# A change to a kernel

A Trainium2 kernel in Tile for eight cores. Each change is traced through the code before it is run; then its result is given, and at the end why.

## The inputs

From the reference program:

~~~python
kernel_name = 'mk_xattn_ffn_d1_seqx_r4_bb3585'
~~~

The reference program's inputs, by name, type and shape, before any split over the cores:

~~~text
x: bfloat16 [8, 256, 512]
ctx_2048: bfloat16 [8, 256, 512]
L0_xattn_ssm_kernel: bfloat16 [32, 512]
L0_xattn_D: bfloat16 [32]
L0_ffn_gate_w: bfloat16 [16, 512]
L0_ffn_w_gate: bfloat16 [16, 512, 352]
L0_ffn_w_up: bfloat16 [16, 512, 352]
L0_ffn_w_down: bfloat16 [16, 352, 512]
L0_ffn_sw_gate: bfloat16 [512, 704]
L0_ffn_sw_up: bfloat16 [512, 704]
L0_ffn_sw_down: bfloat16 [704, 512]
~~~

## The kernel

This version passes the check below. Lines that stand in the diff are not repeated here, as marked.

~~~python
import concourse.bass as bass
from concourse import mybir
from concourse.libnrt import PhysicalAddress, get_dma_mask_from_physical, logical_to_physical_core_id
from concourse.masks import make_identity
BF = mybir.dt.bfloat16
F32 = mybir.dt.float32
I32 = mybir.dt.int32
OP = mybir.AluOpType
AF = mybir.ActivationFunctionType
AX = mybir.AxisListType
G = [list(range(8))]
def input_shard_spec():
    c = ("core_a", "core_b", "hbm")
    return {
        "x": (None, c, None),
        "ctx_2048": (None, c, None),
        "L0_xattn_ssm_kernel": (c, None),
        "L0_xattn_D": (c,),
        "L0_ffn_w_gate": (c, None, None),
        "L0_ffn_w_up": (c, None, None),
        "L0_ffn_w_down": (c, None, None),
    }
def _view(ap, off, dims):
    return bass.AP(ap.tensor, ap.offset + off, [list(ap.ap[0])] + [list(d) for d in dims])
# ... lines 25 to 59 stand in the diff
        wg = sb.tile([128, 2, 4, 352], BF, name="wg")
        wu = sb.tile([128, 2, 4, 352], BF, name="wu")
        wd = sb.tile([128, 2, 3, 512], BF, name="wd")
        with tc.issue_after(wload.ins):
            nc.sync.dma_start(out=swg[:], in_=ins["L0_ffn_sw_gate"][:, :].rearrange("(c p) i -> p c i", p=128))
            nc.sync.dma_start(out=swu[:], in_=ins["L0_ffn_sw_up"][:, :].rearrange("(c p) i -> p c i", p=128))
            nc.sync.dma_start(out=swd[:, 0:5, :], in_=ins["L0_ffn_sw_down"][0:640, :].rearrange("(c p) h -> p c h", p=128))
            nc.sync.dma_start(out=swd[0:64, 5, :], in_=ins["L0_ffn_sw_down"][640:704, :])
            for e in (1, 0):
                nc.sync.dma_start(out=wg[:, e], in_=ins["L0_ffn_w_gate"][e].rearrange("(c p) i -> p c i", p=128))
# ... lines 70 to 179 stand in the diff
                y = bank([128, 320])
                for mb in range(lb + 1):
                    T.matmul(y[:], W[:, h, (lb - mb) * 128:(lb - mb + 1) * 128],
                             kv[:, mb].rearrange("p (b h) d i -> p b h (d i)", h=4)[:, :, h],
                             start=(mb == 0), stop=(mb == lb))
                S.copy(ysb[:, :, h, :], y[:].rearrange("p (b f) -> p b f", b=8))
            yv = ysb[:].rearrange("p b h (d i) -> p (b h) d i", d=5)
            z1 = sb.tile([128, 32, 5, 8], BF, name="z1", bufs=2)
            z2 = sb.tile([128, 32, 3, 8], BF, name="z2", bufs=2)
            V.tensor_tensor(z1[:], yv, bcast(q0, lb, 5), op=OP.mult)
            V.tensor_tensor(z2[:, :, 0:3:2, :], yv[:, :, 1:4:2, :], window(q1, lb, 0, 2), op=OP.mult)
            V.tensor_tensor(z2[:, :, 1, :], yv[:, :, 2, :], _view(q0[:, lb], 2, [[12, 32], [1, 8]]), op=OP.mult)
            ot = bank([128, 32, 8])
            for k in range(2):
                T.matmul(ot[:, 16 * k:16 * k + 16, :], x[:, k, lb * 128:(lb + 1) * 128], ident[:], start=(k == 0), stop=False, skip_group_check=True)
            for d in range(5):
                T.matmul(ot[:, :, d:8], ident[:], z1[:, :, d, 0:8 - d], start=False, stop=False, skip_group_check=True)
                if d:
                    T.matmul(ot[:, :, 0:d], ident[:], z1[:, :, d, 8 - d:8], start=False, stop=False, skip_group_check=True)
# ... lines 199 to 333 stand in the diff
        for j in range(2):
            T.matmul(wep[:, j], E[0:16, j], wt[:], start=True, stop=True)
        wsel = sb.tile([128, 4, 16], F32, name="wsel")
# ... lines 337 to 345 stand in the diff
        V.tensor_scalar(tz[:], wt[:, 0], 0.0, 16384.0, op0=OP.is_equal, op1=OP.mult)
        rw = sb.tile([16, 16, 16], BF, name="rw")
        V.tensor_tensor(rw[:], _view(tz[:], 0, [[0, 16], [1, 16]]), _view(hmask[0:16], 0, [[1, 16], [0, 16]]), op=OP.mult)
        rp = bank([128, 256])
        T.matmul(rp[:], ones[0:32, :], rsel[:], start=True, stop=False)
        T.matmul(rp[:], ones[0:16, :], rw[:], start=False, stop=True)
# ... lines 352 to 372 stand in the diff
                glu(mid, blk, 128 if blk < 2 else 96, wg[:, e], wu[:, e], lambda c: xgT[:, c, e], blk * 128)
            for hf in range(2):
                d = bank([128, 512])
                for blk in range(3):
                    n = 128 if blk < 2 else 96
                    T.matmul(d[:], mid[0:n, blk, hf * 128:(hf + 1) * 128], wd[0:n, e, blk], start=(blk == 0), stop=(blk == 2))
                wc = wcol[:, hf, e:e + 1]
                if e == 1:
                    S.activation(eo[:, e, hf], d[:], AF.Copy, scale=wc)
                else:
                    m = bank([128, 512])
                    for sbk in range(2):
                        T.matmul(m[:], dup[:, sbk, hf * 128:(hf + 1) * 128], eo[:, 1, sbk], start=(sbk == 0), stop=(sbk == 1))
                    ms = sb.tile([128, 512], F32, name="ms", bufs=2)
                    S.copy(ms[:], m[:])
                    V.scalar_tensor_tensor(eo[:, e, hf], d[:], wc, ms[:], op0=OP.mult, op1=OP.add)
                sc = P.indirect_dma_start(out=ypart[:, :], out_offset=bass.IndirectOffsetOnAxis(ap=sidi[:, hf, e:e + 1], axis=0),
                                          in_=eo[:, e, hf], in_offset=None, bounds_check=2047, oob_is_err=False)
# ... lines 391 to 420 stand in the diff
~~~

## The check

Each version is built for the chip and then run in the instruction-level simulator with its race detector on. The run must end, and the outputs must be finite and agree with the reference within bounds. A version can fail by a data race, a semaphore race, a deadlock, NaN or inf, wrong values, a read of memory that it has not written, or a refusal by the build. The simulator fills memory that was never written with NaN and refuses most reads of bytes that still belong to an earlier tile. Tile gives a tile its slot at its first write; tiles of one tag take their slots in the order in which the code first writes them, while other ready work may be reordered; a deadlock over slots is found when the kernel is built.

## Change 1, to the kernel above

~~~diff
--- before.py
+++ after.py
@@ -25,35 +25,48 @@
 def kernel(tc, ins, outs):
     nc = tc.nc
     out = outs[0]
-    x_d, c_d = ins["x"], ins["ctx_2048"]
-    agbuf = nc.dram_tensor("agbuf", [2048, 512], BF)
+    x_d, c_d, ker = ins["x"], ins["ctx_2048"], ins["L0_xattn_ssm_kernel"]
+    ROW = 258
+    agbuf = nc.dram_tensor("agbuf", [2048, ROW], F32)
     ypart = nc.dram_tensor("ypart", [2048, 512], BF)
-    kp = nc.dram_tensor("kp", [4, 640], BF)
+    kp = nc.dram_tensor("kp", [4, 256], BF)
     V, S, P, T = nc.vector, nc.scalar, nc.gpsimd, nc.tensor
     with tc.sbuf_pool(name="sb", bufs=1) as sb, tc.psum_pool(name="ps", bufs=1) as pp:
         def bank(shape, dt=F32):
             return pp.tile(shape, dt, name="bank", tag="bank", bufs=6)
         ctx = sb.tile([128, 2, 512], BF, name="ctx")
         x = sb.tile([128, 2, 512], BF, name="x")
-        kpad = sb.tile([4, 640], BF, name="kpad")
-        kin = sb.tile([4, 512], BF, name="kin")
-        dcol = sb.tile([4, 1], BF, name="dcol")
+        kz = sb.tile([4, 128], BF, name="kz")
+        db = sb.tile([128, 4], BF, name="db")
+        W = sb.tile([128, 4, 512], BF, name="W")
+        gw = sb.tile([16, 512], BF, name="gw")
+        wz = sb.tile([128, 512], BF, name="wz")
         flat = lambda d: d[:, :, :].rearrange("b c l -> (b c) l").rearrange("(k p) l -> p k l", p=128)
-        nc.sync.dma_start(out=kin[:], in_=ins["L0_xattn_ssm_kernel"][:, :])
-        nc.scalar.dma_start(out=dcol[:], in_=ins["L0_xattn_D"][:].unsqueeze(1))
+        kpa, kera = kp[:, :], ker[:, :]
+        V.memset(kz[:], 0.0)
+        V.memset(wz[:], 0.0)
+        nc.sync.dma_start(out=kp[:, 128:256], in_=ker[:, 0:128])
+        nc.scalar.dma_start(out=kp[:, 0:128], in_=kz[:])
         nc.sync.dma_start(out=ctx[:], in_=flat(c_d))
         nc.scalar.dma_start(out=x[:], in_=flat(x_d))
-        gw = sb.tile([16, 512], BF, name="gw")
+        nc.sync.dma_start(out=W[:, :, 0:128], in_=bass.AP(kpa.tensor, 1, [[1, 128], [256, 4], [1, 128]]))
+        dda = ins["L0_xattn_D"][:]
+        nc.scalar.dma_start(out=db[:], in_=bass.AP(dda.tensor, dda.offset, [[0, 128], [1, 4]]))
+        wload = nc.sync.dma_start(out=W[:, :, 128:512], in_=bass.AP(kera.tensor, kera.offset + 1, [[1, 128], [512, 4], [1, 384]]))
         nc.scalar.dma_start(out=gw[:], in_=ins["L0_ffn_gate_w"][:, :])
-        V.memset(kpad[:], 0.0)
-        V.tensor_copy(kpad[:, 128:640], kin[:])
-        V.tensor_add(kpad[:, 128:129], kin[:, 0:1], dcol[:])
-        nc.sync.dma_start(out=kp[:, :], in_=kpad[:])
-        W = sb.tile([128, 4, 512], BF, name="W")
-        kpa = kp[:, :]
-        wload = nc.sync.dma_start(out=W[:], in_=bass.AP(kpa.tensor, 1, [[1, 128], [640, 4], [1, 512]]))
+        def warm(n, src, rhs):
+            t = bank([128, 512])
+            for _ in range(n):
+                T.matmul(t[:], src, rhs, start=True, stop=True, skip_group_check=True)
+        warm(9, wz[:, 0:128], wz[:])
         ident = sb.tile([128, 128], BF, name="ident")
         make_identity(nc, ident[:])
+        ones = sb.tile([128, 128], BF, name="ones")
+        P.memset(ones[:], 1.0)
+        anti = sb.tile([128, 128], BF, name="anti")
+        P.affine_select(out=anti[:], in_=ones[:], pattern=[[1, 128]], compare_op=OP.is_equal, fill=0.0, base=-127, channel_multiplier=1)
+        DJ = sb.tile([128, 4, 128], BF, name="DJ")
+        P.tensor_tensor(DJ[:], _view(anti[:], 0, [[0, 4], [1, 128]]), _view(db[:], 0, [[1, 4], [0, 128]]), op=OP.mult)
         swg = sb.tile([128, 4, 704], BF, name="swg")
         swu = sb.tile([128, 4, 704], BF, name="swu")
         swd = sb.tile([128, 6, 512], BF, name="swd")
@@ -70,110 +83,74 @@
                 nc.sync.dma_start(out=wu[:, e], in_=ins["L0_ffn_w_up"][e].rearrange("(c p) i -> p c i", p=128))
                 nc.sync.dma_start(out=wd[:, e, 0:2], in_=ins["L0_ffn_w_down"][e, 0:256, :].rearrange("(c p) h -> p c h", p=128))
                 nc.sync.dma_start(out=wd[0:96, e, 2], in_=ins["L0_ffn_w_down"][e, 256:352, :])
-        def iota(name, parts, pattern, base, cm, dt=F32):
-            n = 1
-            for _, c in pattern:
-                n *= c
-            t = sb.tile([parts, n], dt, name=name)
-            P.iota(t[:], pattern=pattern, base=base, channel_multiplier=cm, allow_small_or_imprecise_dtypes=True)
-            return t
-        iota16 = iota("iota16", 128, [[1, 16], [0, 32]], 0, 0, BF)
-        iota16x = iota("iota16x", 128, [[16, 16], [0, 32]], -4096, 0, BF)
-        tvh = iota("tvh", 128, [[256, 8], [128, 2], [0, 2]], 0, 0, BF)
-        pcol = iota("pcol", 128, [[0, 1]], 0, 1)
-        lov = iota("lov", 128, [[-1, 16]], 16, 1, I32)
-        ev0 = iota("ev0", 32, [[1, 8], [0, 16]], 0, -1)
-        hv = iota("hv", 32, [[1, 16]], 0, -1)
-        ones = sb.tile([128, 128], BF, name="ones")
-        Tlt = sb.tile([128, 128], BF, name="Tlt")
-        Bm = sb.tile([128, 128], BF, name="Bm")
-        AmB = sb.tile([128, 128], BF, name="AmB")
-        P.memset(ones[:], 1.0)
-        v4 = lambda t: t[:].rearrange("p (a b) -> p a b", a=4)
-        P.affine_select(out=v4(Tlt), in_=v4(ones), pattern=[[32, 4], [0, 32]], compare_op=OP.is_gt, fill=0.0, base=0, channel_multiplier=-1)
-        P.affine_select(out=v4(Bm), in_=v4(ones), pattern=[[-32, 4], [0, 32]], compare_op=OP.is_ge, fill=0.0, base=0, channel_multiplier=1)
-        P.affine_select(out=v4(Bm), in_=v4(Bm), pattern=[[32, 4], [0, 32]], compare_op=OP.is_ge, fill=0.0, base=31, channel_multiplier=-1)
-        P.affine_select(out=AmB[:], in_=Bm[:], pattern=[[-1, 128]], compare_op=OP.is_ge, fill=0.0, base=0, channel_multiplier=1)
-        P.tensor_scalar(AmB[:], AmB[:], -1.0, None, op0=OP.mult)
-        I4k = sb.tile([128, 128], BF, name="I4k")
-        V.tensor_scalar(I4k[:], ident[:], -4096.0, None, op0=OP.mult)
-        lomask = sb.tile([128, 16], F32, name="lomask")
-        V.tensor_scalar(lov[:], lov[:], 15, None, op0=OP.bitwise_and)
-        V.tensor_scalar(lomask[:], lov[:], 0.0, None, op0=OP.is_equal)
-        E = sb.tile([32, 2, 128], BF, name="E")
-        etmp = sb.tile([32, 128], BF, name="etmp")
-        for hf in range(2):
-            V.tensor_scalar(E[:, hf], ev0[:], float(-8 * hf), None, op0=OP.is_equal)
-            V.tensor_scalar(etmp[:], ev0[:], float(-8 * hf - 16), None, op0=OP.is_equal)
-            V.tensor_add(E[:, hf], E[:, hf], etmp[:])
-        hmask = sb.tile([32, 16], F32, name="hmask")
-        htmp = sb.tile([32, 16], F32, name="htmp")
-        V.tensor_scalar(hmask[:], hv[:], 0.0, None, op0=OP.is_equal)
-        V.tensor_scalar(htmp[:], hv[:], -16.0, None, op0=OP.is_equal)
-        V.tensor_add(hmask[:], hmask[:], htmp[:])
-        rgate = sb.tile([128, 4, 8], F32, name="rgate")
-        V.memset(rgate[:], 1.0)
-        V.memset(rgate[:, :, 0:1], 0.0)
-        zer = sb.tile([128, 2048], BF, name="zer")
-        P.memset(zer[:], 0.0)
-        every = sb.tile([128, 8, 2, 512], BF, name="every")
-        P.memset(every[:], 0.0)
-        gs = sb.tile([16, 1], F32, name="gs")
-        gc = sb.tile([16, 512], BF, name="gc")
-        V.tensor_reduce(gs[:], gw[:], axis=AX.X, op=OP.add)
-        V.tensor_scalar(gs[:], gs[:], 1.0 / 512, None, op0=OP.mult)
-        V.tensor_scalar(gc[:], gw[:], gs[:], None, op0=OP.subtract)
-        gwp = bank([128, 4, 16], BF)
-        for c in range(4):
-            T.transpose(gwp[:, c], gc[:, c * 128:(c + 1) * 128], ident[0:16, 0:16])
-        gwT = sb.tile([128, 4, 16], BF, name="gwT")
-        V.tensor_copy(gwT[:], gwp[:])
         mhalf = sb.tile([128, 2], F32, name="mhalf")
         V.memset(mhalf[:], -0.5)
-        def layernorm(dst, src, nm, stat_src=None):
-            st = sb.tile([128, 2, 6], F32, name=nm + "st")
-            mv = sb.tile([128, 2, 2], F32, name=nm + "mv")
-            rs = sb.tile([128, 2], F32, name=nm + "rs")
-            for k in range(2):
-                V.bn_stats(st[:, k], (stat_src or src)[:, k])
-                V.bn_aggr(mv[:, k], st[:, k])
-            V.tensor_scalar(rs[:], mv[:, :, 1], 1e-5, None, op0=OP.add)
-            P.tensor_tensor(rs[:], rs[:], mhalf[:], op=OP.pow)
-            for k in range(2):
-                V.tensor_scalar(dst[:, k], src[:, k], mv[:, k, 0:1], rs[:, k:k + 1], op0=OP.subtract, op1=OP.mult)
-            return rs
-        def transposed(src):
-            t = bank([128, 4, 256], BF)
-            for lb in range(4):
-                for k in range(2):
-                    T.transpose(t[:, lb, k * 128:(k + 1) * 128], src[:, k, lb * 128:(lb + 1) * 128], ident[:])
-            return t
         def extended(src, nm):
-            ps = transposed(src)
-            pv = ps[:].rearrange("p l (g i) -> p l g i", i=8)
             e0 = sb.tile([128, 4, 32, 12], BF, name=nm + "e0")
             e1 = sb.tile([128, 4, 32, 12], BF, name=nm + "e1")
-            S.copy(e0[:, :, :, 0:8], pv)
-            V.tensor_copy(e0[:, :, :, 8:12], pv[:, :, :, 0:4])
-            V.tensor_copy(e1[:, :, :, 0:7], pv[:, :, :, 1:8])
-            S.copy(e1[:, :, :, 7:10], pv[:, :, :, 0:3])
+            for hb in range(2):
+                t = bank([128, 2, 256], BF)
+                for lb in range(2):
+                    for k in range(2):
+                        T.transpose(t[:, lb, k * 128:(k + 1) * 128], src[:, k, (2 * hb + lb) * 128:(2 * hb + lb + 1) * 128], ident[:])
+                pv = t[:].rearrange("p l (g i) -> p l g i", i=8)
+                sl = slice(2 * hb, 2 * hb + 2)
+                S.copy(e0[:, sl, :, 0:8], pv)
+                V.tensor_copy(e1[:, sl, :, 0:7], pv[:, :, :, 1:8])
+                V.tensor_copy(e0[:, sl, :, 8:12], pv[:, :, :, 0:4])
+                S.copy(e1[:, sl, :, 7:10], pv[:, :, :, 0:3])
             return e0, e1
-        ctxr = sb.tile([128, 2, 512], BF, name="ctxr")
-        V.tensor_copy(ctxr[:].rearrange("p k (b l) -> p (k b) l", l=128), _view(ctx[:], 127, [[128, 8], [-1, 128]]))
-        k0, k1 = extended(ctxr, "k")
-        q = sb.tile([128, 2, 512], BF, name="q")
-        layernorm(q, x, "ln1")
-        q0, q1 = extended(q, "q")
         def window(t, blk, d0, nd):
             return _view(t[:, blk], d0, [[12, 32], [2, nd], [1, 8]])
         def bcast(t, blk, nd):
             return _view(t[:, blk], 0, [[12, 32], [0, nd], [1, 8]])
+        ctxr = sb.tile([128, 2, 512], BF, name="ctxr")
+        V.tensor_copy(ctxr[:].rearrange("p k (b l) -> p (k b) l", l=128), _view(ctx[:], 127, [[128, 8], [-1, 128]]))
+        k0, k1 = extended(ctxr, "k")
         kv = sb.tile([128, 4, 32, 5, 8], BF, name="kv")
-        for mb in range(4):
+        def products(mb):
             eng = P if mb == 3 else V
-            eng.tensor_tensor(kv[:, mb, :, 0:5:2, :], bcast(k0, mb, 3), window(k0, mb, 0, 3), op=OP.mult)
-            eng.tensor_tensor(kv[:, mb, :, 1:5:2, :], bcast(k0, mb, 2), window(k1, mb, 0, 2), op=OP.mult)
+            o = eng.tensor_tensor(kv[:, mb, :, 0:5:2, :], bcast(k0, mb, 3), window(k0, mb, 0, 3), op=OP.mult)
+            return eng.tensor_tensor(kv[:, mb, :, 1:5:2, :], bcast(k0, mb, 2), window(k1, mb, 0, 2), op=OP.mult)
+        products(0)
+        V.tensor_tensor(W[:, :, 0:128], W[:, :, 0:128], DJ[:], op=OP.add)
+        q = sb.tile([128, 2, 512], BF, name="q")
+        st = sb.tile([128, 2, 6], F32, name="ln1st")
+        mv = sb.tile([128, 2, 2], F32, name="ln1mv")
+        rs = sb.tile([128, 2], F32, name="ln1rs")
+        for k in range(2):
+            V.bn_stats(st[:, k], x[:, k])
+            V.bn_aggr(mv[:, k], st[:, k])
+        V.tensor_scalar(rs[:], mv[:, :, 1], 1e-5, None, op0=OP.add)
+        P.tensor_tensor(rs[:], rs[:], mhalf[:], op=OP.pow)
+        for k in range(2):
+            V.tensor_scalar(q[:, k], x[:, k], mv[:, k, 0:1], rs[:, k:k + 1], op0=OP.subtract, op1=OP.mult)
+        q0, q1 = extended(q, "q")
+        products(1)
+        products(2)
+        kv3 = products(3)
+        gs = sb.tile([16, 1], F32, name="gs")
+        gc = sb.tile([16, 512], BF, name="gc")
+        gwT = sb.tile([128, 4, 16], BF, name="gwT")
+        rcv = sb.tile([128, 8, 2, 2], BF, name="rcv")
+        rcw = sb.tile([128, 8, 2, 2], BF, name="rcw")
+        snd = sb.tile([128, 8, 2, 2], BF, name="snd")
+        snw = sb.tile([128, 8, 2, 2], BF, name="snw")
         x2T = sb.tile([128, 4, 256], BF, name="x2T")
+        x2 = sb.tile([128, 2, 512], BF, name="x2")
+        stat = sb.tile([128, 2, 2], F32, name="stat")
+        st2 = sb.tile([128, 2, 2, 6], F32, name="ln2st")
+        mv2 = sb.tile([128, 2, 2], F32, name="ln2mv")
+        rs2 = sb.tile([128, 2], F32, name="ln2rs")
+        fin = [pp.tile([128, 512], F32, name="fin%d" % k) for k in range(2)]
+        lgp = bank([128, 2, 16])
+        m8 = sb.tile([128, 2, 8], F32, name="m8")
+        perm = lambda t: t[:].rearrange("p k (s e) -> p s k e", e=2)
+        f2 = lambda t: t[:].rearrange("p r k e -> p r (k e)")
+        agv = agbuf[:, :].rearrange("(r k p) h -> p r k h", p=128, k=2)
+        cc1 = tc.collective(replica_groups=G, shared_outs=[rcv[:], agbuf[:, :], rcw[:]], sems=5)
+        cc = cc1.__enter__()
+        incs = [None] * 5
         for lb in range(4):
             ysb = sb.tile([128, 8, 4, 40], BF, name="ysb", bufs=2)
             for h in range(4):
@@ -199,135 +176,182 @@
             for d in range(3):
                 T.matmul(ot[:], ident[:], z2[:, :, d, :], start=False, stop=(d == 2), skip_group_check=True)
             S.copy(x2T[:, lb], ot[:].rearrange("p g j -> p (g j)"))
-        lgp = bank([128, 2, 16])
-        for k in range(2):
-            for c in range(4):
-                T.matmul(lgp[:, k], x2T[:, c, k * 128:(k + 1) * 128], gwT[:, c], start=(c == 0), stop=(c == 3))
-        lg = sb.tile([128, 2, 16], F32, name="lg")
-        V.tensor_copy(lg[:], lgp[:])
-        m8 = sb.tile([128, 2, 8], F32, name="m8")
-        for k in range(2):
-            V.max(m8[:, k], lg[:, k])
-        snd = sb.tile([128, 8, 2, 2], BF, name="snd")
-        snw = sb.tile([128, 8, 2, 2], BF, name="snw")
-        rcv = sb.tile([128, 8, 2, 2], BF, name="rcv")
-        rcw = sb.tile([128, 8, 2, 2], BF, name="rcw")
-        perm = lambda t: t[:].rearrange("p k (s e) -> p s k e", e=2)
-        f2 = lambda t: t[:].rearrange("p r k e -> p r (k e)")
-        V.tensor_tensor(snd[:], perm(lg), _view(m8[:], 3, [[0, 8], [8, 2], [0, 2]]), op=OP.is_ge)
-        x2p = bank([128, 2, 512], BF)
-        for lb in range(4):
+            if lb == 0:
+                V.tensor_reduce(gs[:], gw[:], axis=AX.X, op=OP.add)
+                V.tensor_scalar(gs[:], gs[:], 1.0 / 512, None, op0=OP.mult)
+                V.tensor_scalar(gc[:], gw[:], gs[:], None, op0=OP.subtract)
+                gwp = bank([128, 4, 16], BF)
+                for c in range(4):
+                    T.transpose(gwp[:, c], gc[:, c * 128:(c + 1) * 128], ident[0:16, 0:16])
+                V.tensor_copy(gwT[:], gwp[:])
             for k in range(2):
-                T.transpose(x2p[:, k, lb * 128:(lb + 1) * 128], x2T[:, lb, k * 128:(k + 1) * 128], ident[:])
-        x2 = sb.tile([128, 2, 512], BF, name="x2")
-        S.copy(x2[:], x2p[:])
-        xn = sb.tile([128, 2, 512], BF, name="xn")
-        rs2 = layernorm(xn, x2, "ln2", x2p)
-        cc1 = tc.collective(replica_groups=G, shared_outs=[rcv[:], agbuf[:, :], rcw[:]], sems=3)
-        cc = cc1.__enter__()
-        i0 = cc.remote_dma_broadcast_einops(f2(rcv), f2(snd), remote_sem=cc.sems[0], rearrange="R p S f -> S p R f")
-        i1 = cc.remote_dma_broadcast_einops(
-            agbuf[:, :].rearrange("(r k p) h -> p r k h", p=128, k=2), xn[:], remote_sem=cc.sems[1], repeat="R p k h -> S p R k h")
-        agtrig = cc.last_trigger
-        for qd in range(4):
-            z = nc.sync.dma_start(
-                out=ypart[512 * qd:512 * (qd + 1), :].rearrange("(p r) h -> p (r h)", p=128), in_=zer[:])
-            tc.add_manual_dep(z.ins, agtrig.ins.name, mybir.DependencyInfo(mybir.DependencyClass.Sync, mybir.DependencyReason.DATA),
-                              reason="the zeros give way to the token exchange")
-        ex = sb.tile([128, 2, 16], F32, name="ex")
-        V.tensor_tensor(ex[:], lg[:], m8[:, :, 0:1].broadcast_to([128, 2, 16]), op=OP.subtract)
-        for k in range(2):
-            S.activation(ex[:, k], ex[:, k], AF.Exp, scale=rs2[:, k:k + 1])
-        em = sb.tile([128, 2, 16], F32, name="em")
-        V.tensor_tensor(perm(em), perm(ex), snd[:], op=OP.mult)
-        zs = sb.tile([128, 2, 1], F32, name="zs")
-        s4 = sb.tile([128, 2, 1], F32, name="s4")
-        V.tensor_reduce(zs[:, :, 0], ex[:], axis=AX.X, op=OP.add)
-        V.tensor_reduce(s4[:, :, 0], em[:], axis=AX.X, op=OP.add)
-        V.scalar_tensor_tensor(s4[:], zs[:], 1e-20, s4[:], op0=OP.mult, op1=OP.add)
-        V.reciprocal(s4[:], s4[:])
-        V.tensor_tensor(snw[:], perm(em), _view(s4[:], 0, [[0, 8], [1, 2], [0, 2]]), op=OP.mult)
-        i2 = cc.remote_dma_broadcast_einops(f2(rcw), f2(snw), remote_sem=cc.sems[2], rearrange="R p S f -> S p R f")
-        cc.wait_inc(cc.sems[0], i0, acquire=[rcv[:]])
-        cc.wait_inc(cc.sems[1], i1, acquire=[agbuf[:, :]])
-        cc.wait_inc(cc.sems[2], i2, acquire=[rcw[:]])
+                T.matmul(lgp[:, k], x2T[:, lb, k * 128:(k + 1) * 128], gwT[:, lb], start=(lb == 0 and k == 0), stop=(lb == 3), skip_group_check=True)
+            if lb == 3:
+                for k in range(2):
+                    V.max(m8[:, k], lgp[:, k])
+                V.tensor_tensor(snd[:], perm(lgp), _view(m8[:], 3, [[0, 8], [8, 2], [0, 2]]), op=OP.is_ge)
+                incs[0] = cc.remote_dma_broadcast_einops(f2(rcv), f2(snd), remote_sem=cc.sems[0], rearrange="R p S f -> S p R f")
+            for k in range(2):
+                T.matmul(fin[k][:, lb * 128:(lb + 1) * 128], x2T[:, lb, k * 128:(k + 1) * 128], ident[:], start=(lb == 0), stop=True, skip_group_check=True)
+            if lb % 2:
+                hb = lb // 2
+                sl = slice(hb * 256, hb * 256 + 256)
+                S.copy(x2[:, 0, sl], fin[0][:, sl])
+                (V.tensor_copy if hb else S.copy)(x2[:, 1, sl], fin[1][:, sl])
+                incs[1 + hb] = cc.remote_dma_broadcast_einops(agv[:, :, :, hb * 128:hb * 128 + 128], x2[:].bitcast(F32)[:, :, hb * 128:hb * 128 + 128], remote_sem=cc.sems[1 + hb], repeat="R p k h -> S p R k h")
+                for k in range(2):
+                    V.bn_stats(st2[:, k, hb], fin[k][:, sl])
+        for k in range(2):
+            V.bn_aggr(mv2[:, k], st2[:, k].rearrange("p c s -> p (c s)"))
+        V.tensor_scalar(rs2[:], mv2[:, :, 1], 1e-5, None, op0=OP.add)
+        P.tensor_tensor(rs2[:], rs2[:], mhalf[:], op=OP.pow)
+        V.tensor_copy(stat[:, :, 0], mv2[:, :, 0])
+        V.tensor_copy(stat[:, :, 1], rs2[:])
+        incs[3] = cc.remote_dma_broadcast_einops(agv[:, :, :, 256:258], stat[:], remote_sem=cc.sems[3], repeat="R p k h -> S p R k h")
+        with tc.high_priority(offset=-260):
+            ex = sb.tile([128, 2, 16], F32, name="ex")
+            V.tensor_tensor(ex[:], lgp[:], m8[:, :, 0:1].broadcast_to([128, 2, 16]), op=OP.subtract)
+            for k in range(2):
+                S.activation(ex[:, k], ex[:, k], AF.Exp, scale=rs2[:, k:k + 1])
+            em = sb.tile([128, 2, 16], F32, name="em")
+            V.tensor_tensor(perm(em), perm(ex), snd[:], op=OP.mult)
+            zs = sb.tile([128, 2, 1], F32, name="zs")
+            s4 = sb.tile([128, 2, 1], F32, name="s4")
+            V.tensor_reduce(zs[:, :, 0], ex[:], axis=AX.X, op=OP.add)
+            V.tensor_reduce(s4[:, :, 0], em[:], axis=AX.X, op=OP.add)
+            V.scalar_tensor_tensor(s4[:], zs[:], 1e-20, s4[:], op0=OP.mult, op1=OP.add)
+            V.reciprocal(s4[:], s4[:])
+            V.tensor_tensor(snw[:], perm(em), _view(s4[:], 0, [[0, 8], [1, 2], [0, 2]]), op=OP.mult)
+            incs[4] = cc.remote_dma_broadcast_einops(f2(rcw), f2(snw), remote_sem=cc.sems[4], rearrange="R p S f -> S p R f")
+        cc.wait_inc(cc.sems[0], incs[0], acquire=[rcv[:]])
+        cc.wait_inc(cc.sems[1], incs[1], acquire=[agbuf[:, :]])
+        cc.wait_inc(cc.sems[2], incs[2], acquire=[agbuf[:, :]])
+        cc.wait_inc(cc.sems[3], incs[3], acquire=[agbuf[:, :]])
+        cc.wait_inc(cc.sems[4], incs[4], acquire=[rcw[:]])
         cc1.__exit__(None, None, None)
+        def iota(name, parts, pattern, base, cm, dt=F32):
+            n = 1
+            for _, c in pattern:
+                n *= c
+            t = sb.tile([parts, n], dt, name=name)
+            P.iota(t[:], pattern=pattern, base=base, channel_multiplier=cm, allow_small_or_imprecise_dtypes=True)
+            return t
+        with tc.issue_after(kv3.ins):
+            iotah = iota("iotah", 128, [[1, 16], [0, 16]], -256, 0, BF)
+            iotal = iota("iotal", 128, [[2, 16], [0, 16]], -15, 0, BF)
+            tvh = iota("tvh", 128, [[256, 8], [128, 2]], 0, 0, BF)
+            pcol = iota("pcol", 128, [[0, 1]], 0, 1)
+            lov = iota("lov", 128, [[-1, 16]], 16, 1, I32)
+            ev0 = iota("ev0", 32, [[1, 8], [0, 16]], 0, -1)
+            hv = iota("hv", 32, [[1, 16]], 0, -1)
+            Tlt = sb.tile([128, 128], BF, name="Tlt")
+            Bm = sb.tile([128, 128], BF, name="Bm")
+            AmB = sb.tile([128, 128], BF, name="AmB")
+            on16 = sb.tile([128, 128], BF, name="on16")
+            P.memset(on16[:], 0.0625)
+            v4 = lambda t: t[:].rearrange("p (a b) -> p a b", a=4)
+            P.affine_select(out=v4(Tlt), in_=v4(on16), pattern=[[32, 4], [0, 32]], compare_op=OP.is_gt, fill=0.0, base=0, channel_multiplier=-1)
+            P.affine_select(out=v4(Bm), in_=v4(on16), pattern=[[-32, 4], [0, 32]], compare_op=OP.is_ge, fill=0.0, base=0, channel_multiplier=1)
+            P.affine_select(out=v4(Bm), in_=v4(Bm), pattern=[[32, 4], [0, 32]], compare_op=OP.is_ge, fill=0.0, base=31, channel_multiplier=-1)
+            P.affine_select(out=AmB[:], in_=Bm[:], pattern=[[-1, 128]], compare_op=OP.is_ge, fill=0.0, base=0, channel_multiplier=1)
+            zer = sb.tile([128, 2048], BF, name="zer")
+            P.memset(zer[:], 0.0)
+            every = sb.tile([128, 8, 2, 512], BF, name="every")
+            for r in range(8):
+                P.memset(every[:, r], 0.0)
+        V.tensor_scalar(iotal[:], iotal[:], 0.03125, None, op0=OP.mult)
+        V.tensor_scalar(AmB[:], AmB[:], -1.0, None, op0=OP.mult)
+        Ia = sb.tile([128, 128], BF, name="Ia")
+        Ib = sb.tile([128, 128], BF, name="Ib")
+        V.tensor_scalar(Ia[:], ident[:], -256.0, None, op0=OP.mult)
+        V.tensor_scalar(Ib[:], ident[:], -0.46875, None, op0=OP.mult)
+        lomask = sb.tile([128, 16], F32, name="lomask")
+        V.tensor_scalar(lov[:], lov[:], 15, None, op0=OP.bitwise_and)
+        V.tensor_scalar(lomask[:], lov[:], 0.0, None, op0=OP.is_equal)
+        E = sb.tile([32, 2, 128], BF, name="E")
+        etmp = sb.tile([32, 2, 128], BF, name="etmp")
+        for hf in range(2):
+            V.tensor_scalar(E[:, hf], ev0[:], float(-8 * hf), None, op0=OP.is_equal)
+            V.tensor_scalar(etmp[:, hf], ev0[:], float(-8 * hf - 16), None, op0=OP.is_equal)
+        V.tensor_add(E[:], E[:], etmp[:])
+        hmask = sb.tile([32, 16], F32, name="hmask")
+        htmp = sb.tile([32, 16], F32, name="htmp")
+        V.tensor_scalar(hmask[:], hv[:], 0.0, None, op0=OP.is_equal)
+        V.tensor_scalar(htmp[:], hv[:], -16.0, None, op0=OP.is_equal)
+        V.tensor_add(hmask[:], hmask[:], htmp[:])
+        rgate = sb.tile([128, 4, 8], F32, name="rgate")
+        V.memset(rgate[:], 1.0)
+        V.memset(rgate[:, :, 0:1], 0.0)
         Mf = sb.tile([128, 4, 8], BF, name="Mf")
         inc_ = sb.tile([128, 4, 8], BF, name="inc_")
         V.tensor_copy(Mf[:], f2(rcv).rearrange("p r a -> p a r"))
         fl = lambda t: t[:].rearrange("p a r -> p (a r)")
         V.tensor_tensor_scan(fl(inc_), fl(rgate), fl(Mf), 0.0, op0=OP.mult, op1=OP.add)
-        rk = bank([128, 8, 4])
-        T.matmul(rk[:], I4k[:], f2(rcv), start=True, stop=False, skip_group_check=True)
-        T.matmul(rk[:], AmB[:], f2(rcv), start=False, stop=False, skip_group_check=True)
-        T.matmul(rk[:], Bm[:], inc_[:].rearrange("p a r -> p r a"), start=False, stop=False, skip_group_check=True)
-        T.matmul(rk[:], Tlt[:], _view(inc_[:], 7, [[0, 8], [8, 4]]), start=False, stop=False, skip_group_check=True)
-        T.matmul(rk[:, :, 2:4], ones[:], _view(inc_[:], 7, [[0, 8], [8, 2]]), start=False, stop=True, skip_group_check=True)
-        vi = sb.tile([128, 32], I32, name="vi")
-        loi = sb.tile([128, 32], I32, name="loi")
-        hii = sb.tile([128, 32], I32, name="hii")
-        lo = sb.tile([128, 32], BF, name="lo")
-        hi = sb.tile([128, 32], BF, name="hi")
-        V.tensor_copy(vi[:], rk[:].rearrange("p r a -> p (r a)"))
-        V.tensor_scalar(hii[:], vi[:], -16, None, op0=OP.bitwise_and)
-        V.tensor_scalar(loi[:], vi[:], 15, None, op0=OP.bitwise_and)
-        V.tensor_copy(hi[:], hii[:])
-        V.tensor_copy(lo[:], loi[:])
-        bc = lambda t: _view(t[:], 0, [[0, 16], [1, 32]])
-        c3 = lambda t: t[:].rearrange("p (a c) -> p a c", c=32)
-        ohl = sb.tile([128, 16, 32], BF, name="ohl")
-        ohh = sb.tile([128, 16, 32], BF, name="ohh")
-        hs = sb.tile([128, 2, 16, 32], BF, name="hs")
-        hw = sb.tile([128, 16, 32], BF, name="hw")
-        V.tensor_tensor(ohh[:], bc(hi), c3(iota16x), op=OP.is_equal)
-        V.tensor_tensor(hs[:, 0], ohh[:], bc(tvh), op=OP.mult)
-        V.tensor_scalar(hs[:, 1], ohh[:], pcol[:], None, op0=OP.mult)
-        V.tensor_tensor(ohl[:], bc(lo), c3(iota16), op=OP.is_equal)
+        rk = bank([128, 2, 8, 2])
+        msk = rcv[:].rearrange("p r k e -> p e r k")
+        ri = inc_[:].rearrange("p (k e) r -> p e r k", e=2)
+        last = lambda ks: _view(inc_[:], 7, [[8, 2], [0, 8], [16, ks]])
+        T.matmul(rk[:], Ia[:], msk, start=True, stop=False, skip_group_check=True)
+        T.matmul(rk[:], Ib[:], msk, start=False, stop=False, skip_group_check=True)
+        T.matmul(rk[:], AmB[:], msk, start=False, stop=False, skip_group_check=True)
+        T.matmul(rk[:], Bm[:], ri, start=False, stop=False, skip_group_check=True)
+        T.matmul(rk[:], Tlt[:], last(2), start=False, stop=False, skip_group_check=True)
+        T.matmul(rk[:, :, :, 1], on16[:], _view(inc_[:], 7, [[8, 2], [0, 8]]), start=False, stop=True, skip_group_check=True)
+        lo = sb.tile([128, 2, 16], BF, name="lo")
+        hi = sb.tile([128, 2, 16], BF, name="hi")
+        rkf = rk[:].rearrange("p e r k -> p e (r k)")
+        RND = 12582912.0
+        V.tensor_scalar(hi[:], rkf, RND, RND, op0=OP.add, op1=OP.subtract)
+        V.tensor_tensor(lo[:], rkf, hi[:], op=OP.subtract)
+        ohl = sb.tile([128, 2, 16, 16], BF, name="ohl")
+        ohh = sb.tile([128, 2, 16, 16], BF, name="ohh")
+        hs = sb.tile([128, 2, 2, 16, 16], BF, name="hs")
+        hw = sb.tile([128, 2, 16, 16], BF, name="hw")
+        c3 = lambda t: t[:].rearrange("p (a c) -> p a c", c=16)
+        digits = lambda t: _view(t[:], 0, [[0, 16], [1, 16]])
         tab = sb.tile([32, 2, 16], BF, name="tab")
-        tp = bank([32, 2, 16])
-        hsv = hs[:].rearrange("p j a c -> p (j a) c")
+        esel = sb.tile([128, 2, 2, 16], F32, name="esel")
+        idx = sb.tile([128, 2, 2], I32, name="idx")
+        xg = sb.tile([128, 2, 2, ROW], F32, name="xg")
+        gath = []
         for e in (1, 0):
+            ec = lambda t: _view(t[:, e], 0, [[0, 16], [1, 16]])
+            V.tensor_tensor(ohh[:, e], ec(hi), c3(iotah), op=OP.is_equal)
+            S.activation(hs[:, e, 1], ohh[:, e], AF.Copy, scale=pcol[:])
+            V.tensor_tensor(ohl[:, e], ec(lo), c3(iotal), op=OP.is_equal)
+            V.tensor_tensor(hs[:, e, 0], ohh[:, e], digits(tvh), op=OP.mult)
+            tp = bank([32, 16])
+            hsv = hs[:, e].rearrange("p j a c -> p (j a) c")
             for n in range(16):
-                T.matmul(tp[:, e], hsv[:, :, 2 * n + e], ohl[:, :, 2 * n + e], start=(n == 0), stop=(n == 15))
-        V.tensor_copy(tab[:], tp[:])
-        ep = bank([128, 2, 2, 16])
-        for j in range(2):
-            T.matmul(ep[:, j], E[:, j], tab[:], start=True, stop=True)
-        esel = sb.tile([128, 4, 16], F32, name="esel")
-        V.tensor_tensor(esel[:], ep[:].rearrange("p j e l -> p (j e) l"), _view(lomask[:], 0, [[0, 4], [1, 16]]), op=OP.mult)
-        idx = sb.tile([128, 2, 2], I32, name="idx")
-        with nc.allow_low_precision(reason="one integer below 2048 among zeros"):
-            V.tensor_reduce(idx[:].rearrange("p j e -> p (j e)"), esel[:], axis=AX.X, op=OP.add)
-        xg = sb.tile([128, 2, 2, 512], BF, name="xg")
+                T.matmul(tp[:], hsv[:, :, n], ohl[:, e, :, n], start=(n == 0), stop=(n == 15))
+            V.tensor_copy(tab[:, e], tp[:])
+            ep = bank([128, 2, 16])
+            for j in range(2):
+                T.matmul(ep[:, j], E[:, j], tab[:, e], start=True, stop=True)
+            V.tensor_tensor(esel[:, e], ep[:], _view(lomask[:], 0, [[0, 2], [1, 16]]), op=OP.mult)
+            with nc.allow_low_precision(reason="one integer below 2048 among zeros"):
+                V.tensor_reduce(idx[:, e], esel[:, e], axis=AX.X, op=OP.add)
         for e in (1, 0):
             for hf in range(2):
-                P.indirect_dma_start(out=xg[:, e, hf], out_offset=None, in_=agbuf[:, :],
-                                     in_offset=bass.IndirectOffsetOnAxis(ap=idx[:, hf, e:e + 1], axis=0))
-        xnp = transposed(xn)
-        xnT = sb.tile([128, 4, 256], BF, name="xnT")
-        V.tensor_copy(xnT[:], xnp[:])
-        smid = sb.tile([128, 6, 256], BF, name="smid")
-        def glu(mid, blk, n, wgv, wuv, rhs, i0):
-            gu = bank([128, 2, 256])
-            for j, w in enumerate((wgv, wuv)):
-                for c in range(4):
-                    T.matmul(gu[0:n, j], w[:, c, i0:i0 + n], rhs(c), start=(c == 0), stop=(c == 3))
-            sg = sb.tile([128, 256], BF, name="sg", bufs=3)
-            S.activation(sg[0:n], gu[0:n, 0], AF.Silu)
-            V.tensor_tensor(mid[0:n, blk], sg[0:n], gu[0:n, 1], op=OP.mult)
-        for blk in range(6):
-            glu(smid, blk, 128 if blk < 5 else 64, swg, swu, lambda c: xnT[:, c], blk * 128)
-        fin = [pp.tile([128, 512], F32, name="fin%d" % k) for k in range(2)]
-        for k in range(2):
-            T.matmul(fin[k][:], ident[:], x2[:, k], start=True, stop=False, skip_group_check=True)
-            for blk in range(6):
-                n = 128 if blk < 5 else 64
-                T.matmul(fin[k][:], smid[0:n, blk, k * 128:(k + 1) * 128], swd[0:n, blk], start=False, stop=False, skip_group_check=True)
-        V.tensor_tensor(hw[:], ohh[:], _view(rcw[:], 0, [[0, 16], [1, 32]]), op=OP.mult)
+                g = P.indirect_dma_start(out=xg[:, e, hf], out_offset=None, in_=agbuf[:, :],
+                                         in_offset=bass.IndirectOffsetOnAxis(ap=idx[:, e, hf:hf + 1], axis=0))
+                gath.append(g)
+        for qd in range(4):
+            z = nc.sync.dma_start(
+                out=ypart[512 * qd:512 * (qd + 1), :].rearrange("(p r) h -> p (r h)", p=128), in_=zer[:])
+            tc.add_manual_dep(z.ins, gath[1].ins.name, mybir.DependencyInfo(mybir.DependencyClass.Sync, mybir.DependencyReason.DATA),
+                              reason="the zeros give way to the token exchange")
+        xgn = sb.tile([128, 2, 2, 512], BF, name="xgn")
+        xgT = sb.tile([128, 4, 2, 256], BF, name="xgT")
+        for e in (1, 0):
+            for hf in range(2):
+                sv = xg[:, e, hf, 256:258]
+                V.tensor_scalar(xgn[:, e, hf], xg[:, e, hf, 0:256].bitcast(BF), sv[:, 0:1], sv[:, 1:2], op0=OP.subtract, op1=OP.mult)
         wp = bank([16, 2, 16])
         for e in (1, 0):
+            V.tensor_tensor(hw[:, e], ohh[:, e], _view(rcw[:], e, [[0, 16], [2, 16]]), op=OP.mult)
             for n in range(16):
-                T.matmul(wp[:, e], hw[:, :, 2 * n + e], ohl[:, :, 2 * n + e], start=(n == 0), stop=(n == 15))
+                T.matmul(wp[:, e], hw[:, e, :, n], ohl[:, e, :, n], start=(n == 0), stop=(n == 15), skip_group_check=True)
         wt = sb.tile([16, 2, 16], BF, name="wt")
         V.tensor_copy(wt[:], wp[:])
         wep = bank([128, 2, 2, 16])
@@ -337,9 +361,10 @@
         V.tensor_tensor(wsel[:], wep[:].rearrange("p j e l -> p (j e) l"), _view(lomask[:], 0, [[0, 4], [1, 16]]), op=OP.mult)
         wcol = sb.tile([128, 2, 2], F32, name="wcol")
         V.tensor_reduce(wcol[:].rearrange("p j e -> p (j e)"), wsel[:], axis=AX.X, op=OP.add)
+        idxv = idx[:].rearrange("p e j -> p j e")
         sidx = sb.tile([128, 2, 2], F32, name="sidx")
         V.tensor_scalar(sidx[:], wcol[:], 0.0, 16384.0, op0=OP.is_equal, op1=OP.mult)
-        V.tensor_tensor(sidx[:], sidx[:], idx[:], op=OP.add)
+        V.tensor_tensor(sidx[:], sidx[:], idxv, op=OP.add)
         rsel = sb.tile([32, 16, 16], BF, name="rsel")
         V.tensor_tensor(rsel[:], _view(tab[:], 0, [[0, 16], [1, 16]]), _view(hmask[:], 0, [[1, 16], [0, 16]]), op=OP.mult)
         tz = sb.tile([16, 16], BF, name="tz")
@@ -352,21 +377,28 @@
         dup = sb.tile([128, 2, 256], BF, name="dup")
         dcnt = sb.tile([128, 2], F32, name="dcnt")
         bval = sb.tile([128, 2], F32, name="bval")
-        V.scalar_tensor_tensor(bval[:], sidx[:, :, 1], 2.0, idx[:, :, 1], op0=OP.mult, op1=OP.subtract)
+        V.scalar_tensor_tensor(bval[:], sidx[:, :, 1], 2.0, idx[:, 1], op0=OP.mult, op1=OP.subtract)
         for hf in range(2):
             V.tensor_scalar(dup[:, hf], rp[:], bval[:, hf:hf + 1], 0.0, op0=OP.is_equal, op1=OP.add, accum_out=dcnt[:, hf:hf + 1])
         V.scalar_tensor_tensor(sidx[:, :, 1], dcnt[:], 16384.0, sidx[:, :, 1], op0=OP.mult, op1=OP.add)
         sidi = sb.tile([128, 2, 2], I32, name="sidi")
         V.tensor_copy(sidi[:], sidx[:])
-        xgT = sb.tile([128, 4, 2, 256], BF, name="xgT")
+        def glu(mid, blk, n, wgv, wuv, rhs, i0):
+            gu = bank([128, 2, 256])
+            for j, w in enumerate((wgv, wuv)):
+                for c in range(4):
+                    T.matmul(gu[0:n, j], w[:, c, i0:i0 + n], rhs(c), start=(c == 0), stop=(c == 3))
+            sg = sb.tile([128, 256], BF, name="sg", bufs=3)
+            S.activation(sg[0:n], gu[0:n, 0], AF.Silu)
+            V.tensor_tensor(mid[0:n, blk], sg[0:n], gu[0:n, 1], op=OP.mult)
         eo = sb.tile([128, 2, 2, 512], BF, name="eo")
         scat = []
-        for e in (1, 0):
+        def expert(e):
             for cp in range(2):
                 t = bank([128, 2, 256], BF)
-                for c in range(2):
-                    for hf in range(2):
-                        T.transpose(t[:, c, hf * 128:(hf + 1) * 128], xg[:, e, hf, (cp * 2 + c) * 128:(cp * 2 + c + 1) * 128], ident[:])
+                for hf in range(2):
+                    for c in range(2):
+                        T.transpose(t[:, c, hf * 128:(hf + 1) * 128], xgn[:, e, hf, (cp * 2 + c) * 128:(cp * 2 + c + 1) * 128], ident[:])
                 (V.tensor_copy if cp else S.copy)(xgT[:, cp * 2:cp * 2 + 2, e], t[:])
             mid = sb.tile([128, 3, 256], BF, name="mid%d" % e)
             for blk in range(3):
@@ -391,30 +423,48 @@
                 for o in scat:
                     tc.declare_no_dep(sc.ins, o.ins, reason="the scatters write different rows")
                 scat.append(sc)
+        expert(1)
+        expert(0)
+        xn = sb.tile([128, 2, 512], BF, name="xn")
+        for k in range(2):
+            V.tensor_scalar(xn[:, k], x2[:, k], mv2[:, k, 0:1], rs2[:, k:k + 1], op0=OP.subtract, op1=OP.mult)
+        xnT = sb.tile([128, 4, 256], BF, name="xnT")
+        for hb in range(2):
+            t = bank([128, 2, 256], BF)
+            for c in range(2):
+                for k in range(2):
+                    T.transpose(t[:, c, k * 128:(k + 1) * 128], xn[:, k, (2 * hb + c) * 128:(2 * hb + c + 1) * 128], ident[:])
+            S.copy(xnT[:, 2 * hb:2 * hb + 2], t[:])
+        smid = sb.tile([128, 6, 256], BF, name="smid")
+        for blk in range(6):
+            glu(smid, blk, 128 if blk < 5 else 64, swg, swu, lambda c: xnT[:, c], blk * 128)
+        for k in range(2):
+            for blk in range(6):
+                n = 128 if blk < 5 else 64
+                T.matmul(fin[k][:], smid[0:n, blk, k * 128:(k + 1) * 128], swd[0:n, blk], start=False, stop=False, skip_group_check=True)
         yr = [sb.tile([128, 8, 512], BF, name="yr%d" % k) for k in range(2)]
         yv = ypart[:, :].rearrange("(r k p) h -> k p r h", p=128, k=2)
-        with tc.collective(replica_groups=G, shared_outs=[t[:] for t in yr], sems=2) as cc:
+        fo = [sb.tile([128, 512], BF, name="fo%d" % k) for k in range(2)]
+        with tc.collective(replica_groups=G, shared_outs=[t[:] for t in yr] + [every[:]], sems=4) as cc:
             incs = [cc.remote_dma_broadcast_einops(yr[k][:], yv[k], remote_sem=cc.sems[k], rearrange="R p S h -> S p R h") for k in range(2)]
+            warm(36, eo[:, 0, 1, 0:128], eo[:, 0, 1])
             for k in range(2):
                 cc.wait_inc(cc.sems[k], incs[k], acquire=[yr[k][:]])
-        fo = [sb.tile([128, 512], BF, name="fo%d" % k) for k in range(2)]
-        for k in range(2):
-            for r in range(8):
-                T.matmul(fin[k][:], ident[:], yr[k][:, r], start=False, stop=(r == 7), skip_group_check=True)
-            (S.copy if k else V.tensor_copy)(fo[k][:], fin[k][:])
-        with tc.collective(replica_groups=G, shared_outs=[every[:]], sems=2) as cc:
-            for k in range(2):
+                for r in range(8):
+                    T.matmul(fin[k][:], ident[:], yr[k][:, r], start=False, stop=(r == 7), skip_group_check=True)
+                V.tensor_copy(fo[k][:, 0:256], fin[k][:, 0:256])
+                S.copy(fo[k][:, 256:512], fin[k][:, 256:512])
                 for arm in tc.SwitchCoreId([mybir.EngineType.Pool]):
                     rank = arm.logical % 8
                     root = logical_to_physical_core_id(arm.logical - rank, arm.node_id_4, trn_type="TRN2")
                     mask = get_dma_mask_from_physical(arm.pa.phys, root)
                     engs = [e for e in range(16) if mask >> e & 1][-8:]
                     pa = PhysicalAddress.from_phys(root)
-                    cc.remote_dma(every[:, rank, k], fo[k][:], remote_sem=cc.sems[k], pid=pa.pnc, routing_id=pa.rid,
+                    cc.remote_dma(every[:, rank, k], fo[k][:], remote_sem=cc.sems[2 + k], pid=pa.pnc, routing_id=pa.rid,
                                   dma_engine_mask=sum(1 << e for e in engs))
                     if rank == 0:
-                        cc.wait_inc(cc.sems[k], 64, acquire=[every[:, :, k]])
+                        cc.wait_inc(cc.sems[2 + k], 64, acquire=[every[:, :, k]])
         ov = out[:, :, :].rearrange("(k b) (r j) h -> k b j r h", k=2, r=8)
         for k in range(2):
             for b in range(4):
-                [nc.sync, nc.scalar][b % 2].dma_start(out=ov[k, b], in_=every[b * 32:(b + 1) * 32, :, k, :])
+                nc.sync.dma_start(out=ov[k, b], in_=every[b * 32:(b + 1) * 32, :, k, :])
~~~

### Trace

1. Inventory, in diff order.
 - Hunk 1: `agbuf` becomes [2048, 258] F32 and `kp` [4, 256]. `W` is loaded in two DMAs and D is added through `anti`/`DJ`. A 9-matmul `warm` uses one "bank" tile.
 - Hunk 2: constants move later. `extended` uses two half banks. `kv` goes through `products`. `fin` is allocated early and `lgp` is opened before the loop. cc1 gets 5 semaphores.
 - Hunk 3: the gate logits, `snd`, x2 and three of the five sends go inside the lb loop. Sums are 1/16-scaled, digits are split by rounding, tables are per expert, gathers move 258 F32, and normalization follows the gather.
 - Hunks 4 to 6: `idxv`, `idx[:, 1]`, `glu` moved, `expert(e)`, the shared FFN after the experts, and the two last collectives merged with sems=4.

2. Does `W` hold the same Toeplitz values? Before, W[p,h,c] = kpad[1+p+c], with ker[t] at 128+t.
 - First part: address 1+p+256h+c, c≤127, largest 1+127+127=255, inside a 256 row. kp[:, 0:128] comes from `kz`, memset to 0, and kp[:, 128:256] from ker.
 - Second part: c=128+j reads ker[1+p+j], largest 1+127+383=511, the last element.
 - D sat at kpad[128], that is p+c=127. `base=-127, channel_multiplier=1`, pattern [1,128] selects exactly p+c=127. `DJ[p,h,c]` = anti × db[p,h], and `db` is loaded by a stride-0 partition read of 4 values.
 - The add rounds to bf16 as the old `tensor_add` did. Both writes of `kp` precede the read in code, and Tile orders them. Equal values.

3. PSUM count: 6 "bank" slots plus fin0 and fin1 is 8 banks, all of PSUM. Can `lgp` starve the tag? Its first write comes after lb=0's y, ot and gwp. It is held until `ex` is computed, leaving 5 slots. `ex` needs `lgp`, `m8` and `rs2`, and `rs2` comes from `fin`, none of them a later bank tile. So `lgp` can always be released, and no cycle exists. `warm` tiles have no reader and release after their matmuls.

4. Do the interleaved accumulations lose sums? `lgp`: start only at lb=0, k=0.
 - That clears the whole bank's bits; k=1 writes columns 16..31 with bits clear and overwrites; lb=1..3 accumulate in both.
 - `fin[k]`: start at lb=0 clears the bank; lb=1 writes columns 128..255 with clear bits, an overwrite; lb=3 likewise at 384..511. Later `smid` and `yr` matmuls with start=False find all 512 columns set and add onto x2.
 - The Trainium skill's PSUM page states this rule: the starting matmul clears bits over the whole bank in its quadrants, and later ones overwrite where clear. The sums hold.
 - Copies and `bn_stats` read `fin[k]` while PE goes on; same-bank accesses of two engines are serialized by Tile.

5. `gwT` at lb=0: gs, gc, gwp and gwT are written just before the first `gwT[:, lb]` read, with all four c. `ident` exists earlier. `V.max`, `perm(lgp)` and `ex` each take one PSUM tensor as input, legal for VectorE.

6. Token rows: x2 as F32 is [128,2,256]; hb=0 sends columns 0..127, hb=1 128..255, stat 256..257. 258 columns are covered. Rows r*256+k*128+p over 8 cores cover all 2048. Writing x2's second half while the first half is being sent touches other bytes. `bn_aggr` gets 2×6=12 numbers for two equal halves, so mean and variance are right. The F32 view of two finite bf16 numbers is finite.

7. Semaphores of cc1: sems[0] rcv, [1] and [2] the halves, [3] stat, [4] rcw; each has one send and one wait with its own count. Could the wait on sems[4] be queued ahead of its own low-priority send and hang? The `high_priority(offset=-260)` block precedes the waits in code, and send and wait both name `rcw`, the wait as its acquired output, which should order them. The helper's source is not printed; nothing printed shows a wait preceding its send.

8. Rank arithmetic. `Bm`, `Tlt` come from 0.0625, `AmB` from `Bm` times -1, so counts arrive as r/16. A selected entry also gets -256 and -0.46875.
 - With r=16h+l the value is (h-256)+(2l-15)/32. l=0 gives -15/32, l=15 gives +15/32, so rounding gives h-256 always.
 - `RND`=1.5·2^23 rounds to an integer in VectorE's FP32 arithmetic.
 - iotah runs -256..-241 and iotal (-15+2l)·0.03125; all fit bf16's eight bits.
 - Unselected entries have hi≥0 and match nothing; r≥256 gives hi≥-240, no match either. Digits agree.

9. Index orders. `msk` is (e,r,k), rk [128,2,8,2]. `inc_` has a=2k+e; `last(2)` has offsets 7+8e+16k, correct; the last matmul adds k=0 totals at 7+8e into k=1 only. tvh has 16 entries 256r+128k, matching n=(r k); `rcw` at e+2n matches (r,k,e). `idx[:, e, hf]` is (e,j), `idxv` turns it to (j,e), `idx[:, 1]` is the j vector for `bval`. `tab` is [32,2,16], both halves written before `rsel` reads e=0.

10. Starts in shared banks: `ep` and `wp` start a second group after the first finished; only bits are cleared, so data stays.

11. After the gather: `sv` holds mean and rstd from columns 256 and 257, both FP32 scalars, and 256 F32 viewed as BF is 512. Every `xg` row is gathered before `xgn`. The zero DMAs wait for `gath[1]`; scatters follow them through `ypart`, and only scatter pairs are declared independent. That order stands.

12. Pool order: `issue_after(kv3.ins)` ties iota and memsets behind the mb=3 products on Pool. These need only k0 and k1, so no cycle. `iotal` and `AmB` are changed by VectorE after Pool writes them.

13. Merged last collective: can root hang? On root, Pool waits for sems[2]=64 inside k=0. Every core's k=0 send needs only yr[0], whose broadcasts for both k were issued first. Eight senders on 8 engines give 64; sems[3] counts k=1 separately. `every` is memset before it is offered in `shared_outs`, and outputs read it after. No circular wait. `warm(36)` reads `eo[:, 0, 1]`, written by `expert(0)`.

14. Weighing: no printed fault remains. The riskiest new access is the accumulation onto `fin`, opened in the lb loop and closed by `start=(lb == 0)` in a bank of its own. Next is the deprioritised `rcw` send, whose order depends on unseen code. Forecast: it should pass.

Verdict before the run: it passes the check (chance of passing: 82 in 100).

### Result

The version passed the check.

## Why change 1 passed

A near version failed with a data race:

~~~text
concourse.bass_interp.WorkerRaceCondition: Worker process crashed during simulation: 1 (exit code 1), 7 (exit code 1)
Worker 1 raised bass_rust.RaceCondition: Multi-core race on rcv_225: prior op issued by core 0, current op issued by core 0 (detected on core 0)
READ(rcv_225) without proper synchronization with prior op WRITE(rcv_225) that updates collective_0_88 to 2, but this READ only waited on collective_0_88 >= 0.
[cut]
~~~

From that version to this one (the hunks that bear on the fault; 4 others are left out):

~~~diff
--- before.py
+++ after.py
@@ -199,15 +199,35 @@
                 S.copy(x2[:, 0, sl], fin[0][:, sl])
                 (V.tensor_copy if hb else S.copy)(x2[:, 1, sl], fin[1][:, sl])
-                incs[1 + hb] = cc.remote_dma_broadcast_einops(agv[:, :, :, sl], x2[:, :, sl], remote_sem=cc.sems[1 + hb], repeat="R p k h -> S p R k h")
+                incs[1 + hb] = cc.remote_dma_broadcast_einops(agv[:, :, :, hb * 128:hb * 128 + 128], x2[:].bitcast(F32)[:, :, hb * 128:hb * 128 + 128], remote_sem=cc.sems[1 + hb], repeat="R p k h -> S p R k h")
                 for k in range(2):
                     V.bn_stats(st2[:, k, hb], fin[k][:, sl])
-        statf = stat[:].bitcast(F32)
         for k in range(2):
             V.bn_aggr(mv2[:, k], st2[:, k].rearrange("p c s -> p (c s)"))
         V.tensor_scalar(rs2[:], mv2[:, :, 1], 1e-5, None, op0=OP.add)
         P.tensor_tensor(rs2[:], rs2[:], mhalf[:], op=OP.pow)
-        V.tensor_copy(statf[:, :, 0], mv2[:, :, 0])
-        V.tensor_copy(statf[:, :, 1], rs2[:])
-        incs[3] = cc.remote_dma_broadcast_einops(agv[:, :, :, 512:516], stat[:], remote_sem=cc.sems[3], repeat="R p k h -> S p R k h")
+        V.tensor_copy(stat[:, :, 0], mv2[:, :, 0])
+        V.tensor_copy(stat[:, :, 1], rs2[:])
+        incs[3] = cc.remote_dma_broadcast_einops(agv[:, :, :, 256:258], stat[:], remote_sem=cc.sems[3], repeat="R p k h -> S p R k h")
+        with tc.high_priority(offset=-260):
+            ex = sb.tile([128, 2, 16], F32, name="ex")
+            V.tensor_tensor(ex[:], lgp[:], m8[:, :, 0:1].broadcast_to([128, 2, 16]), op=OP.subtract)
+            for k in range(2):
+                S.activation(ex[:, k], ex[:, k], AF.Exp, scale=rs2[:, k:k + 1])
+            em = sb.tile([128, 2, 16], F32, name="em")
+            V.tensor_tensor(perm(em), perm(ex), snd[:], op=OP.mult)
+            zs = sb.tile([128, 2, 1], F32, name="zs")
+            s4 = sb.tile([128, 2, 1], F32, name="s4")
+            V.tensor_reduce(zs[:, :, 0], ex[:], axis=AX.X, op=OP.add)
+            V.tensor_reduce(s4[:, :, 0], em[:], axis=AX.X, op=OP.add)
+            V.scalar_tensor_tensor(s4[:], zs[:], 1e-20, s4[:], op0=OP.mult, op1=OP.add)
+            V.reciprocal(s4[:], s4[:])
+            V.tensor_tensor(snw[:], perm(em), _view(s4[:], 0, [[0, 8], [1, 2], [0, 2]]), op=OP.mult)
+            incs[4] = cc.remote_dma_broadcast_einops(f2(rcw), f2(snw), remote_sem=cc.sems[4], rearrange="R p S f -> S p R f")
+        cc.wait_inc(cc.sems[0], incs[0], acquire=[rcv[:]])
+        cc.wait_inc(cc.sems[1], incs[1], acquire=[agbuf[:, :]])
+        cc.wait_inc(cc.sems[2], incs[2], acquire=[agbuf[:, :]])
+        cc.wait_inc(cc.sems[3], incs[3], acquire=[agbuf[:, :]])
+        cc.wait_inc(cc.sems[4], incs[4], acquire=[rcw[:]])
+        cc1.__exit__(None, None, None)
         def iota(name, parts, pattern, base, cm, dt=F32):
             n = 1
@@ -312,24 +332,4 @@
             with nc.allow_low_precision(reason="one integer below 2048 among zeros"):
                 V.tensor_reduce(idx[:, e], esel[:, e], axis=AX.X, op=OP.add)
-        ex = sb.tile([128, 2, 16], F32, name="ex")
-        V.tensor_tensor(ex[:], lgp[:], m8[:, :, 0:1].broadcast_to([128, 2, 16]), op=OP.subtract)
-        for k in range(2):
-            S.activation(ex[:, k], ex[:, k], AF.Exp, scale=rs2[:, k:k + 1])
-        em = sb.tile([128, 2, 16], F32, name="em")
-        V.tensor_tensor(perm(em), perm(ex), snd[:], op=OP.mult)
-        zs = sb.tile([128, 2, 1], F32, name="zs")
-        s4 = sb.tile([128, 2, 1], F32, name="s4")
-        V.tensor_reduce(zs[:, :, 0], ex[:], axis=AX.X, op=OP.add)
-        V.tensor_reduce(s4[:, :, 0], em[:], axis=AX.X, op=OP.add)
-        V.scalar_tensor_tensor(s4[:], zs[:], 1e-20, s4[:], op0=OP.mult, op1=OP.add)
-        V.reciprocal(s4[:], s4[:])
-        V.tensor_tensor(snw[:], perm(em), _view(s4[:], 0, [[0, 8], [1, 2], [0, 2]]), op=OP.mult)
-        incs[4] = cc.remote_dma_broadcast_einops(f2(rcw), f2(snw), remote_sem=cc.sems[4], rearrange="R p S f -> S p R f")
-        cc.wait_inc(cc.sems[0], incs[0], acquire=[rcv[:]])
-        cc.wait_inc(cc.sems[1], incs[1], acquire=[agbuf[:, :]])
-        cc.wait_inc(cc.sems[2], incs[2], acquire=[agbuf[:, :]])
-        cc.wait_inc(cc.sems[3], incs[3], acquire=[agbuf[:, :]])
-        cc.wait_inc(cc.sems[4], incs[4], acquire=[rcw[:]])
-        cc1.__exit__(None, None, None)
         for e in (1, 0):
             for hf in range(2):
~~~

The place that could most easily have broken is the first read of `rcv`: `V.tensor_copy(Mf[:], f2(rcv).rearrange("p r a -> p a r"))`, followed by the `rk` matmuls through `msk`.

One rule of the tools decides: by default `cc.wait_inc` executes nothing and holds no engine. It makes later reads and writes of the acquired buffer on this core wait for the count, and does not hold those that stand before it in the code. Its place in the code before the reader is therefore the protection.

Here `cc.wait_inc(cc.sems[0], incs[0], acquire=[rcv[:]])` stands right after the sends, ahead of `Mf`.

In the near version the five waits stood after the index loop ending in `V.tensor_reduce(idx[:, e], esel[:, e], axis=AX.X, op=OP.add)`, behind every one of those `rcv` readers. The message fits: a READ of `rcv_225` "only waited on collective_0_88 >= 0", while the WRITE brings the count to 2. It names no instruction; the reader is likely the `Mf` copy or an `rk` matmul.

In that version `agbuf` and `rcw` were still read after their waits, so only `rcv` was exposed. Moving the weight block and waits up, ahead of `Mf`, removes the fault. The F32 rows carry the same bytes and play no part in it.

On a chip. No chip run of this version is shown, and a pass in the simulator leaves that open.

The trace in hindsight. The forecast was right, but no step set the waits against the first `rcv` read, the real risk.

Step 7 supposes a wait "queued ahead of its own low-priority send"; `cc.wait_inc` is not queued and executes nothing by default. Its "should order them" was a guess about unprinted code.

Step 13 says "On root, Pool waits for sems[2]=64"; without `block_collective=True` no engine is held there, and later reads and writes of `every[:, :, k]` on that core wait. It also says the k=0 send "needs only yr[0]"; `fo[0]` also needs `fin[0]`, with its `x2T` and `smid` matmuls.

Step 3 says "none of them a later bank tile"; `m8` and `fin` need lb 1 to 3, which is 12 `y` and 3 `ot` tiles written after `lgp`, rotating in the other five slots. The pass settles that doubt.

Step 14 says the accumulation onto `fin` is "closed by `start=(lb == 0)`"; that flag opens it, and the last `yr` matmul, with `stop=(r == 7)`, ends it.

To carry over. When a change moves readers of a received buffer or its `cc.wait_inc`, check that the wait with that buffer in `acquire=` stands before every such read in the code, since it protects only later accesses.
